# Sigmoid context attention, causal latent attention and one-hot routed experts with layer norms

A Trainium2 kernel in raw Bass, and a series of changes to it. Each change is traced through the code, then its result is given.

The class `Queues` keeps one instruction list per engine: `put` appends the waits an instruction needs and then the instruction, and, given a `sig`, returns a mark, a semaphore with the count it reaches; `play` emits each list in order. The context comes in blocks loaded in halves by the sync queue; the scalar engine copies each half to a rounded high part (`th`, `nh`), the vector engine subtracts to get the low part (`tl`, `nl`), and three matmul passes form keys, scores and values. `bank(i)` is one of eight PSUM banks of 512 fp32 columns, shared over time by many products. Later stages do layer norm, latent attention with a softmax, and two groups of four experts. Only marks order different engines; within the tensor queue, the Trainium skill's page "TensorE: Matmul & The Clock Gate" states that matmuls start and complete in program order.

## The inputs

The reference program's inputs, by name, type and shape:

~~~text
x: float32 [1, 256, 512]
ctx_1024: float32 [1, 25088, 512]
L0_xattn_Wq: float32 [128, 512]
L0_xattn_bq: float32 [128]
L0_xattn_Wk: float32 [128, 512]
L0_xattn_bk: float32 [128]
L0_xattn_Wv: float32 [512, 512]
L0_xattn_bv: float32 [512]
L0_attn_W_kv_down: float32 [512, 128]
L0_attn_W_k_up: float32 [128, 512]
L0_attn_W_v_up: float32 [128, 512]
L0_attn_W_q: float32 [512, 512]
L0_attn_W_q_rope: float32 [512, 32]
L0_attn_W_k_rope: float32 [128, 32]
L0_attn_W_o: float32 [512, 512]
L0_ffn_gate_w: float32 [8, 512]
L0_ffn_wg: float32 [8, 512, 128]
L0_ffn_wu: float32 [8, 512, 128]
L0_ffn_wd: float32 [8, 128, 512]
~~~

## The kernel

This version passes the check below. Parts that the changes do not touch are left out, as marked.

~~~python
from contextlib import ExitStack
import concourse.bass as bass
from concourse import mybir
ALU = mybir.AluOpType
ACT = mybir.ActivationFunctionType
F32 = mybir.dt.float32
F32R = mybir.dt.float32r
BF16 = mybir.dt.bfloat16
U32 = mybir.dt.uint32
AX_X = mybir.AxisListType.X
P = 128
T = 256
D = 512
TILE = 2048
EPS = 1e-5
class Queues:
    def __init__(self, nc, ctx):
        self.nc, self.ctx = nc, ctx
        self.lists = {e: [] for e in ("sync", "scalar", "vector", "gpsimd", "tensor")}
        self.sems, self.count, self.seen = {}, {}, {}
    def put(self, eng, fn, waits=(), sig=None, inc=1):
        for m in waits:
            sem, value = m
            if self.seen.get((eng, sem), 0) < value:
                self.seen[(eng, sem)] = value
                self.lists[eng].append(("wait", self.sems[sem], value))
        if sig is None:
            self.lists[eng].append(("do", fn, None, 0))
            return None
        if sig not in self.sems:
            self.sems[sig] = self.ctx.enter_context(self.nc.semaphore("s_" + sig))
            self.count[sig] = 0
        self.count[sig] += inc
        self.lists[eng].append(("do", fn, self.sems[sig], inc))
        return sig, self.count[sig]
    def dma(self, eng, dst, src, sig, waits=()):
        return self.put(eng, lambda e: e.dma_start(dst, src), waits, sig, 16)
    def play(self, eng, e):
        for item in self.lists[eng]:
            if item[0] == "wait":
                e.wait_ge(item[1], item[2])
            else:
                ins = item[1](e)
                if item[2] is not None:
                    ins.then_inc(item[2], item[3])
def program(nc, x, ctxn, ctxt, wkt, wqt, wvt, bqk, bv, kvd, kup, vup, wq, qrope, krope, wo, gate, wg, wu, wd,
            cossin, ident, mask, iota, out):
    NB = ctxn.shape[0] // D
    SC = 1.0 / float(P) ** 0.5
    with ExitStack() as ctx:
        q = Queues(nc, ctx)
        put, dma = q.put, q.dma
        def sb(name, shape, dt=F32):
            return ctx.enter_context(nc.sbuf_tensor(name, shape, dt))
        def several(name, n, shape, dt=F32):
            with ExitStack() as group:
                return [group.enter_context(nc.sbuf_tensor(f"{name}{i}", shape, dt)) for i in range(n)]
        def once(name, shape, dt=F32):
            with nc.sbuf_tensor(name, shape, dt) as t:
                return t
        ps = [ctx.enter_context(nc.psum_tensor(f"ps{i}", [P, 1024], F32)) for i in range(4)]
        def bank(i):
            return ps[i // 2][:, 512 * (i % 2):512 * (i % 2) + 512]
# ... lines 64 to 105 left out
        def sm(name, shape, dt=F32):
            return stream.enter_context(nc.sbuf_tensor(name, shape, dt))
        rawt = sm("rawt", [P, TILE])
        rawn = sm("rawn", [P, TILE])
        th = sm("th", [P, TILE], F32R)
        tl = sm("tl", [P, TILE], F32R)
        nh = [sm("nh0", [P, TILE], F32R)]
        raw1 = once("raw1", [P, TILE])
        nh.append(sm("nh1", [P, TILE], F32R))
        nl = [sm(f"nl{i}", [P, TILE], F32R) for i in range(2)]
        kph = sm("kph", [P, 512], F32R)
        kpl = sm("kpl", [P, 512], F32R)
        wk_s = sm("wk_s", [P, 512])
        wkh = sm("wkh", [P, 512], F32R)
        wkl = sm("wkl", [P, 512], F32R)
        qph = sm("qph", [P, T], F32R)
        qpl = sm("qpl", [P, T], F32R)
# ... lines 123 to 127 left out
        wq_s = proj.enter_context(nc.sbuf_tensor("wq_s", [P, 4, D], F32))
# ... lines 129 to 140 left out
        def sa(name, shape, dt=F32):
            return att.enter_context(nc.sbuf_tensor(name, shape, dt))
# ... lines 143 to 147 left out
        rt = rtx.enter_context(nc.sbuf_tensor("rt", [32, 6, T], F32))
# ... lines 149 to 158 left out
        DX = [dma("sync", x_s[:, r, :], xr[:, r, :], f"dx{r}") for r in range(2)]
        DWK = dma("scalar", wk_s[:], wkt, "dwk")
        DID = dma("scalar", id_s[:], ident, "did")
        wq0 = zf
        DBK = dma("scalar", bqk_s[:], bqk, "dbk")
        ctn = ctxn.rearrange("(b p j) d -> b p (j d)", p=P, j=4)
        HALF = (slice(0, TILE // 2), slice(TILE // 2, TILE))
        n_rd, t_rd, n_ld, t_ld = {}, {}, {}, {}
        wst = h_s[:].rearrange("p a b -> p (a b)")
        def raw_t(b):
            return raw1 if b == 1 else rawt
        def load_t(b, k):
            old = [] if b < 2 else t_rd[0, k] if b == 2 else t_rd[b - 1, k]
            t_ld[b, k] = dma("sync", raw_t(b)[:, HALF[k]], ctxt[b][:, HALF[k]], f"dt{k}{'b' if b == 1 else ''}", old)
        KW, KL = {}, {}
        def raw_n(b, k):
            return wst if (b, k) == (1, 1) else rawn[:, HALF[k]]
        def load_n(b, k):
            old = [] if b == 0 else hm if (b, k) == (1, 1) else n_rd[0, 1] if (b, k) == (2, 1) else n_rd[b - 1, k]
            n_ld[b, k] = dma("sync", raw_n(b, k), ctn[b][:, HALF[k]], "dn1b" if (b, k) == (1, 1) else f"dn{k}", old)
        for k in range(2):
            load_t(0, k)
        DWQ = dma("sync", wq0[:, 0:512], wqt, "dwq")
        load_n(0, 0)
        for k in range(2):
            load_t(1, k)
        load_n(0, 1)
        Th, Tl, Nh, Nl, KP, KPH, KPL, S, ZF, ZH, ZL, AV, ZA = ({} for _ in range(13))
        def split_t(b, k):
            n = HALF[k]
            free = [] if b == 0 else [KW[k], Tl[0, k]] if b == 1 else [KP[b - 1]]
            Th[b, k] = put("scalar", lambda e: e.activation(th[:, n], raw_t(b)[:, n], ACT.Copy), [t_ld[b, k], *free], "th")
            return lambda: split_tl(b, k)
        def split_tl(b, k):
            n = HALF[k]
            Tl[b, k] = put("vector", lambda e: e.tensor_tensor(tl[:, n], raw_t(b)[:, n], th[:, n], ALU.subtract),
                           [t_ld[b, k], Th[b, k]] + ([KL[k]] if b == 1 else []), "tl")
            t_rd[b, k] = [Th[b, k], Tl[b, k]]
            if b == 0:
                load_t(2, k)
            elif 2 <= b < NB - 1:
                load_t(b + 1, k)
        def split_n(b, k, later=False):
            n, s_ = HALF[k], b % 2
            av = [AV[b - 2]] if b >= 2 else [m for k_ in range(2) for m in t_rd[1, k_]] if b else []
            Nh[b, k] = put("scalar", lambda e: e.activation(nh[s_][:, n], raw_n(b, k), ACT.Copy), [n_ld[b, k]] + av, "nh")
            def low():
                Nl[b, k] = put("vector", lambda e: e.tensor_tensor(nl[s_][:, n], raw_n(b, k), nh[s_][:, n], ALU.subtract),
                               [n_ld[b, k], Nh[b, k]] + av, "nl")
                n_rd[b, k] = [Nh[b, k], Nl[b, k]]
                if (b, k) == (0, 1):
                    load_n(2, 1)
                elif b + 1 < NB and (b, k) != (1, 1):
                    load_n(b + 1, k)
            return low if later else low()
        WZ = put("gpsimd", lambda e: e.memset(wz[:], 0.0), (), "wz")
        for k in range(22):
            put("tensor", lambda e: e.matmul(bank(7), wz[:, 0:P], wz[:], start=True, stop=True), [WZ])
        Z0 = put("gpsimd", lambda e: e.memset(zacc[:], 0.0), (), "pz")
        ONE = put("gpsimd", lambda e: e.memset(one_s[:], 1.0), (), "pz")
        SQ0 = put("vector", lambda e: e.memset(sq[:], 1.0), (), "sq0")
        WARM = [put("scalar", lambda e: e.activation(sq[0:1, 1:2], sq[0:1, 0:1], ACT.Sqrt), [SQ0], "lnw")]
        WKH = put("scalar", lambda e: e.activation(wkh[:], wk_s[:], ACT.Copy), [DWK], "wkh")
        def stat(k, n=2):
            return st[:, k:k + n]
        mv = st[:, 12:16].rearrange("p (r k) -> p r k", r=2)
        m = None
        for r in range(2):
            m = put("vector", lambda e, r=r: e.bn_stats(st[:, 6 * r:6 * r + 6], x_s[:, r, :]), [DX[r]], "ln")
# ... lines 228 to 233 left out
        m = put("vector", lambda e: e.reciprocal(stat(26), stat(24)), [m], "ln")
        def first_keys(w, t, c, wait, opens=False, mark=None):
            n = slice(512 * c, 512 * c + 512)
            return put("tensor", lambda e: e.matmul(bank(0), w[:, c * P:(c + 1) * P], t[:, n], start=opens,
                                                    stop=mark == "kp"), wait, mark)
        def first_rows(r):
            h = put("vector", lambda e: e.tensor_scalar(h_s[:, r, :], x_s[:, r, :], mv[:, r, 0:1], stat(26 + r, 1),
                                                        ALU.subtract, ALU.mult), [m], "lnh")
            for k in range(4):
                f = put("tensor", lambda e, k=k: e.transpose(bank(6 + r)[:, k * P:(k + 1) * P],
                                                             h_s[:, r, k * P:(k + 1) * P], id_s[:]),
                        [h, DID], "lnt" if k == 3 else None)
            return f
        put("scalar", lambda e: e.activation(sq[0:1, 6:7], sq[0:1, 0:1], ACT.Sigmoid), [SQ0], "sgw")
        low_t = [split_t(0, k) for k in range(2)]
        hm = [first_rows(r) for r in range(2)]
        WK = put("vector", lambda e: e.tensor_tensor(wkl[:], wk_s[:], wkh[:], ALU.subtract), [WKH], "wkl")
        load_n(1, 1)
        low_t[0]()
        for k in range(2):
            for c in (2 * k, 2 * k + 1):
                first_keys(wkh, th, c, [WKH, Th[0, k]], opens=c == 0)
            for c in (2 * k, 2 * k + 1):
                KW[k] = first_keys(wkl, th, c, [WK], mark="kw" if c % 2 else None)
        for c in range(2):
            KL[0] = first_keys(wkh, tl, c, [Tl[0, 0]], mark="kl" if c else None)
        tp = [bank(6 + r).rearrange("p (c n) -> p c n", c=4) for r in range(2)]
        hm = [put("scalar", lambda e: e.activation(hT[:, :, 0:P], tp[0], ACT.Copy, scale=2.0), [hm[0]], "lne_a"),
              put("vector", lambda e: e.tensor_scalar(hT[:, :, P:T], tp[1], 2.0, None, ALU.mult), [hm[1]], "lne_v")]
        low_t[1]()
        for c in range(4):
            QP_PE = put("tensor", lambda e, c=c: e.matmul(bank(6)[:, 0:T], wq0[:, c * P:(c + 1) * P], hT[:, c, :],
                                                          start=(c == 0), stop=(c == 3)), hm + [DWQ], "qp" if c == 3 else None)
        for c in range(2, 4):
            KP[0] = KL[1] = first_keys(wkh, tl, c, [Tl[0, 1]], mark="kp" if c == 3 else None)
        EARLY = [(0, 0), (0, 1), (1, 0), (1, 1)]
        LATER = [(0, 2), (0, 3), (1, 2), (1, 3), (2, 0), (2, 1), (2, 2), (2, 3)]
        def keys(b, turns=None):
            for i, c in turns or [(i, c) for i in range(3) for c in range(4)]:
                w, t = [(wkh, th), (wkl, th), (wkh, tl)][i]
                old = [KPL[b - 2]] if b >= 2 and i == 0 else []
                wait = old + [WKH, WK, Tl[b, c // 2] if i == 2 else Th[b, c // 2]]
                KP[b] = put("tensor", lambda e, w=w, t=t, c=c, i=i: e.matmul(
                    bank(b % 2), w[:, c * P:(c + 1) * P], t[:, c * 512:(c + 1) * 512],
                    start=(i == 0 and c == 0), stop=(i == 2 and c == 3)), wait, "kp" if (i, c) == (2, 3) else None)
        def key_parts(b):
            KPH[b] = put("scalar", lambda e: e.activation(kph[:], bank(b % 2), ACT.Identity, bias=bqk_s[:, 1:2]),
                         [KP[b], DBK] + ([S[b - 1]] if b else []), "kph")
            KPL[b] = put("vector", lambda e: e.scalar_tensor_tensor(
                out=kpl[:], in0=bank(b % 2), scalar=bqk_s[:, 1:2], in1=kph[:],
                op0=ALU.add, op1=ALU.subtract), [KPH[b]], "kpl")
        def scores(b):
            turns = [(j, i) for j in range(4) for i in range(3)] if b else [(j, i) for i in range(3) for j in range(4)]
            for j, i in turns:
# ... lines 288 to 290 left out
                wait = [[KPH[b], QPH], [QP], [KPL[b]]][i] + [ZF[k] for k in (b - 1,) if k in ZF]
                m = put("tensor", lambda e, o=o, js=js, k=k, w=w, i=i, j=j: e.matmul(
                    o, k[:, js], w[:], start=(i == 0 and j % 2 == 0), stop=(i == 2 and j % 2 == 1)), wait,
                    "s" if (i == 2 and j % 2) else None)
# ... lines 295 to 297 left out
        def weights(b):
            for g in range(2):
                gs = slice(512 * g, 512 * g + 512)
                m = put("scalar", lambda e, g=g, gs=gs: e.activation(zf[:, gs], bank(2 + g), ACT.Sigmoid, scale=SC),
                        [S[b, g]] + ([ZL[b - 1], ZA[b - 1]] if b else [QP_PE]), "zf")
            ZF[b] = m
            av = [AV[b - 2]] if b >= 2 else []
            ZH[b] = put("scalar", lambda e: e.activation(zh[b % 2][:], zf[:], ACT.Copy), [ZF[b]] + av, "zh")
            ZL[b] = put("vector", lambda e: e.tensor_tensor(zl[b % 2][:], zf[:], zh[b % 2][:], ALU.subtract), [ZH[b]] + av, "zl")
        def weight_sum(b):
            ZA[b] = put("vector", lambda e: e.tensor_tensor(zacc[:], zacc[:], zf[:], ALU.add),
                        [ZF[b], Z0] + ([ZA[b - 1]] if b else []), "za")
        def values(b, js=range(4), rs=(0, 1), sig="av"):
# ... lines 311 to 319 left out
                for j in js:
                    turns += [(j, r, i) for i in (0, 2, 1) for r in rs] if j == 0 else \
                        [(j, r, i) for r in rs for i in range(3)]
            for j, r, i in turns:
                z, n = passes[i]
                nH, nL = Nh[b, j // 2], Nl[b, j // 2]
                wait = {0: [ZH[b], nH], 1: [ZL[b]], 2: [nL]}[i]
                AV[b] = put("tensor", lambda e, z=z, n=n, i=i, j=j, r=r: e.matmul(
                    bank(4 + r), z[:, j * T + r * P:j * T + r * P + P], n[:, j * D:(j + 1) * D],
                    start=(b == 0 and i == 0 and j == 0), stop=(b == NB - 1 and i == 2 and j == 3)),
                    wait, sig if (j, r, i) == (3, rs[-1], 2) else None)
            return AV[b]
        split_n(0, 0)
        low_1 = split_t(1, 0)
        QPH = put("scalar", lambda e: e.activation(qph[:], bank(6)[:, 0:T], ACT.Identity, bias=bqk_s[:, 0:1]),
                  [QP_PE, DBK], "qph")
        QP = put("vector", lambda e: e.scalar_tensor_tensor(
            out=qpl[:], in0=bank(6)[:, 0:T], scalar=bqk_s[:, 0:1], in1=qph[:], op0=ALU.add, op1=ALU.subtract),
            [QPH], "qpl")
        keys(1, EARLY)
        key_parts(0)
        low_1()
        split_t(1, 1)()
        late = [(kvd_s[:], kvd), (qr_s[:], qrope), (kr_s[:], krope), (kup_s[:], kup),
                (vup_s[:], vup), (gate_s[:], gate), (cs_s[:], cossin), (mk_s[:], mask), (io_s[:], iota), (bv_s[:], bv)]
        def flat(t):
            return t.rearrange("p a b -> p (a b)")
        ups = [tuple(flat(t[:, 2 * k:2 * k + 2]) for t in (wvt, wvh, wvl)) for k in range(2)]
        ups += [tuple(flat(t[:, c]) for t in m) for m in ((wg, wgh, wgl), (wu, wuh, wul)) for c in range(4)]
        UP, DUP = [], []
        def up_load(i):
            DUP.append(dma("sync", wst, ups[i][0], "dup", UP[-1:]))
        def up_split(i):
            _, hi, lo = ups[i]
            m = put("scalar", lambda e: e.activation(hi, wst, ACT.Copy), DUP[-1:], "uph")
            UP.append(put("vector", lambda e: e.tensor_tensor(lo, wst, hi, ALU.subtract), [m], "upl"))
        for b in range(NB):
            if b < NB - 1:
# ... lines 358 to 360 left out
                if b == 0:
                    split_n(0, 1)
                weight_sum(b)
                key_parts(b + 1)
                for k in range(2):
                    if b + 2 < NB:
                        split_t(b + 2, k)()
                for k in range(2):
                    split_n(b + 1, k)
                if b >= 2 and late:
                    LATE = dma("sync", *late.pop(0), "dlate")
# ... lines 372 to 377 left out
                if b == NB - 2:
                    DWO = dma("sync", wo_s[:], wo, "dwo", n_rd[NB - 1, 0] + n_rd[NB - 1, 1])
                    DWD = [dma("sync", wds[k][:], wd[:, 2 * k:2 * k + 2, :].rearrange("p a b -> p (a b)"), f"dwd{k}",
                               [KP[NB - 1]]) for k in range(2)]
            if b < NB - 2:
                values(b)
# ... lines 384 to 388 left out
        ZS = put("vector", lambda e: e.tensor_reduce(zsum[:], zacc[:].rearrange("p (j n) -> p n j", j=4), AX_X, ALU.add),
                 [ZA[last]], "zs")
        values(last - 1, (0, 1, 2), (1,))
        DONE = [values(last, rs=(0,), sig="av0")]
        values(last - 1, (3,), (1,))
        x1, y_s, yT = x_s, h_s, hT
        def half(r):
            return slice(r * P, r * P + P)
        def transposes(src, r, bk, wait, sig):
            for k in range(4):
                m = put("tensor", lambda e, k=k: e.transpose(bank(bk)[:, k * P:(k + 1) * P],
                                                             src[:, r, k * P:(k + 1) * P], id_s[:]),
                        wait, sig if k == 3 else None)
            return m
        def chunks(bk):
            return bank(bk).rearrange("p (c n) -> p c n", c=4)
        def table(fn):
            put("scalar", lambda e: e.activation(sq[0:1, 1:2], sq[0:1, 0:1], fn), [SQ0], None)
        def sum_out(r):
            return put("scalar", lambda e: e.activation(y_s[:, r, :], bank(4 + r), ACT.Copy), [DONE[r]], "ya")
        def sum_turned(r, bk, mark):
            hi = put("scalar", lambda e: e.activation(yTh[:, :, half(r)], chunks(bk), ACT.Copy), [mark], "yt_e")
            lo = put("vector", lambda e: e.tensor_tensor(yTl[:, :, half(r)], chunks(bk), yTh[:, :, half(r)], ALU.subtract),
                     [hi, ZS], "yt_l")
            return hi, lo
        def project_v(r, bk, wait):
            hi, lo = YT[r]
            for i, (t, w, mark) in enumerate(((yTh, wvh, hi), (yTh, wvl, hi), (yTl, wvh, lo))):
                for c in range(4):
                    m = put("tensor", lambda e, t=t, w=w, c=c, i=i: e.matmul(
                        bank(bk), t[:, c, half(r)], w[:, c, :], start=(i == 0 and c == 0), stop=(i == 2 and c == 3)),
                        [mark, UP[1], *wait], "xp" if (i, c) == (2, 3) else None)
            return m
        def split_o(k):
            n = slice(2 * k, 2 * k + 2)
            hi = put("scalar", lambda e: e.activation(flat(woh[:, n]), flat(wo_s[:, n]), ACT.Copy), [DWO], "woh")
            return lambda: put("vector", lambda e: e.tensor_tensor(flat(wol[:, n]), flat(wo_s[:, n]), flat(woh[:, n]),
                                                                   ALU.subtract), [hi], "wol")
        def col(r, k, n=1):
            return st[:, 32 * r + k:32 * r + k + n]
        def norm_stats(r, bk, wait):
            X = put("vector", lambda e: e.tensor_tensor(x1[:, r, :], bank(bk), x1[:, r, :], ALU.add), wait, "x1")
            m = put("vector", lambda e: e.bn_stats(col(r, 0, 6), x1[:, r, :]), [X], "ln")
            m = put("vector", lambda e: e.bn_aggr(col(r, 8, 2), col(r, 0, 6)), [m], "ln")
            m = put("vector", lambda e: e.tensor_scalar(col(r, 12), col(r, 9), EPS, None, ALU.add), [m], "ln")
            return X, put("scalar", lambda e: e.activation(col(r, 14), col(r, 12), ACT.Sqrt), [m], "lnq")
        def norm_rows(r, mark):
            m = put("vector", lambda e: e.reciprocal(col(r, 16), col(r, 14)), [mark], "ln")
            m = put("vector", lambda e: e.scalar_tensor_tensor(
                out=col(r, 18), in0=col(r, 12), scalar=col(r, 16), in1=col(r, 14), op0=ALU.mult, op1=ALU.add), [m], "ln")
            m = put("vector", lambda e: e.reciprocal(col(r, 20), col(r, 18)), [m], "ln")
            return put("vector", lambda e: e.tensor_scalar(h_s[:, r, :], x1[:, r, :], col(r, 8), col(r, 20),
                                                           ALU.subtract, ALU.mult), [m], "lnh")
        table(ACT.Sqrt)
        YA = sum_out(0)
        m = transposes(y_s, 0, 6, [YA], "yt")
        YT = [sum_turned(0, 6, m)]
# ... lines 446 to 449 left out
        XM = [project_v(0, 2, [ZF[last]])]
        low_o = [split_o(k) for k in range(2)]
        ZR = put("vector", lambda e: e.tensor_copy(zcol[:], bank(0)[:, 0:2]), [m], "zr")
        for r in range(2):
            XB = put("vector", lambda e, r=r: e.scalar_tensor_tensor(
# ... lines 455 to 460 left out
        YB = [put("scalar", lambda e, w=w: e.activation(y_s[:, 1, w], bank(5)[:, w], ACT.Copy), [DONE[1]], "ya")
              for w in (slice(0, T), slice(T, D))]
        HN = [norm_rows(0, RS[0])]
        for k in range(4):
            m = put("tensor", lambda e, k=k: e.transpose(bank(7)[:, k * P:(k + 1) * P], y_s[:, 1, k * P:(k + 1) * P],
                                                         id_s[:]), [YB[k // 2]], "yt" if k == 3 else None)
        n = transposes(h_s, 0, 0, [HN[0], ZR], "lnt")
        YT.append(sum_turned(1, 7, m))
        HT = [[put("vector", lambda e: e.tensor_scalar(hT[:, :, half(0)], chunks(0), 2.0, None, ALU.mult), [n], "lne_v")]]
        WOL = low_o[1]()
        XM.append(project_v(1, 3, []))
        def project(psum, weights_of, rows, wait, sig):
            for c in range(4):
                m = put("tensor", lambda e, c=c: e.matmul(psum, weights_of(c), hT[:, c, rows], start=(c == 0),
                                                          stop=(c == 3)), wait, sig if c == 3 else None)
            return m
        CKV, QR, KR, KT, VT = ({} for _ in range(5))
        def latents(r, b_c, b_q, b_k, b_v, wait):
            n = half(r)
            m = project(bank(b_c)[:, 0:P], lambda c: kvd_s[:, c, :], n, [*HT[r], *wait], "ck")
            CKV[r] = put("scalar", lambda e: e.activation(ckv[:, n], bank(b_c)[:, 0:P], ACT.Copy), [m], "ckv")
            QR[r] = project(bank(b_q)[:, 0:P], lambda c: qr_s[:, c, :], n, [X1[r], YT[1][0]], "qr")
            KR[r] = put("tensor", lambda e: e.matmul(bank(b_c)[:, 0:P], kr_s[:], ckv[:, n], start=True, stop=True),
                        [CKV[r]], "kr")
            for t in range(4):
                KT[r] = put("tensor", lambda e, t=t: e.matmul(bank(b_k)[:, P * t:P * t + P], kup_s[:, P * t:P * t + P],
                                                              ckv[:, n], start=(t == 0), stop=(t == 3)), [X1[r]],
                            "k" if t == 3 else None)
            values_up(r, b_v, 0)
        def values_up(r, b_v, k):
            w = slice(T * k, T * k + T)
            VT[r] = put("tensor", lambda e: e.matmul(bank(b_v)[:, w], ckv[:, half(r)], vup_s[:, w], start=k == 0, stop=k == 1),
                        [], "v" if k else None)
        ROT, KA, QA, VE = {}, {}, {}, {}
        def turned(which, r, bk, mark):
            n, k = half(r), 3 * which
            put("vector", lambda e: e.tensor_tensor(rt[:, k, n], bank(bk)[0:32, 0:P], cs_s[0:32, n], ALU.mult), [mark], "rt")
            m = put("vector", lambda e: e.tensor_tensor(rt[:, k + 1, n], bank(bk)[32:64, 0:P], cs_s[32:64, n], ALU.mult),
                    [], "rt")
            return put("vector", lambda e: e.tensor_tensor(rt[:, k + 2, n], rt[:, k, n], rt[:, k + 1, n], ALU.add), [m], "rt")
        def spread(which, r, dst, mark, u):
            n, k = half(r), 3 * which
            d, a = dst[64 * u + 32:64 * u + 64, :, n], rt[:, k + 2:k + 3, n].to_broadcast([32, 8, P])
            if u and r:
                m = put("scalar", lambda e: e.activation(d, a, ACT.Copy), [mark], "roa")
            else:
                m = put("vector", lambda e: e.tensor_copy(d, a), [mark], "ro")
            ROT.setdefault((which, r), []).append(m)
        def k_copies(r, bk, part=range(4)):
            src = bank(bk).rearrange("p (t n) -> p t n", t=4)
            for i in part:
                KA[r] = put("scalar", lambda e, i=i: e.activation(
                    ka[64 * (i % 2):64 * (i % 2) + 32, i // 2::2, half(r)], src[32 * i:32 * i + 32], ACT.Copy), [KT[r]], "ka")
        def q_copies(g, mark, src, slots):
            done = []
            for i in range(4):
                d, b = qa[64 * (i % 2):64 * (i % 2) + 32, slots(i), :], src[32 * i:32 * i + 32]
                if i % 2:
                    done.append(put("vector", lambda e, b=b, d=d: e.tensor_copy(d, b), [mark], "qav"))
                else:
                    done.append(put("scalar", lambda e, b=b, d=d: e.activation(d, b, ACT.Copy), [mark], "qaa"))
            QA[g] = done
        def query(t, o, wait):
            return project(o, lambda c: wq_s[:, c, P * t:P * t + P], slice(0, T), wait, "q")
        latents(0, 1, 2, 4, 6, [])
        X1[1], RS[1] = norm_stats(1, 3, [XM[1]])
        k_copies(0, 4, range(2))
        HN.append(norm_rows(1, RS[1]))
        m = [put("tensor", lambda e, k=k: e.transpose(bank(0 if k < 2 else 7)[:, k * P:(k + 1) * P],
                                                      h_s[:, 1, k * P:(k + 1) * P], id_s[:]),
                 [HN[1], *HT[0], *YT[1]], "lnt") for k in range(4)]
        values_up(0, 6, 1)
        HT.append([put("vector", lambda e: e.tensor_scalar(hT[:, 0:2, half(1)], chunks(0)[:, 0:2], 2.0, None, ALU.mult),
                       [m[1]], "lne_v"),
                   put("scalar", lambda e: e.activation(hT[:, 2:4, half(1)], chunks(7)[:, 2:4], ACT.Copy, scale=2.0),
                       [m[3]], "lne_a")])
        k_copies(0, 4, range(2, 4))
        f = turned(0, 0, 2, QR[0])
        spread(0, 0, qa, f, 0)
        spread(0, 0, qa, f, 1)
        latents(1, 5, 7, 3, 0, [YB[1]])
        values_up(1, 0, 1)
        VE[0] = put("scalar", lambda e: e.activation(v_s[:, 0, :], bank(6), ACT.Copy), [VT[0]], "ve_a")
        table(ACT.Exp)
        f = KT0 = turned(1, 0, 1, KR[0])
        spread(1, 0, ka, f, 0)
        spread(1, 0, ka, f, 1)
        k_copies(1, 3)
        query(0, bank(1)[:, 0:T], [KT0, *HT[1], DWQ2])
        QT = query(1, bank(1)[:, T:2 * T], [])
        f = turned(0, 1, 7, QR[1])
# ... lines 552 to 556 left out
        QT = query(2, bank(2)[:, 0:T], ROT[0, 0])
        VE[1] = put("scalar", lambda e: e.activation(v_s[:, 1, :], bank(0), ACT.Copy), [VT[1]], "ve_a")
        units = [(0, list(range(8))), (1, list(range(4))), (0, list(range(8, 16)))] + \
            [(1, list(range(4 * k, 4 * k + 4))) for k in range(1, 4)]
        NU = len(units)
        SB, TB = ((4, 6), (5, 7)), (0, 3)
        SS, NM, EX, TR, WT, PV, AE, RR = ({} for _ in range(8))
        def sbank(p, u):
            return bank(SB[p % 2][u])
        def a_scores(p):
# ... lines 567 to 570 left out
            for i, h in enumerate(heads):
                u, k = h % 2, i // 2
                rows = slice(64 * u, 64 * u + 64)
                put("tensor", lambda e, h=h, u=u, k=k, rows=rows, i=i: e.matmul(
                    sbank(p, u)[:, n * k:n * k + n], qa[rows, h // 2, half(qt)], ka[rows, h // 2, 0:n],
                    start=(i < 2), stop=False), wait + ([EX[p - 2, u]] if p >= 2 else []))
            c = 512 // n
            for u in range(2):
                o = sbank(p, u).rearrange("p (c n) -> p c n", c=c)[:, :, n - P:n]
                SS[p, u] = put("tensor", lambda e, o=o: e.matmul(
                    o, mk_s[:, 1, :], mk_s[:, 0:1, :].to_broadcast([P, c, P]), start=False, stop=True), [], "ss")
        def a_max(p, u):
            qt, heads = units[p]
            c, k = 4 // (qt + 1), 2 * p + u
            v = sbank(p, u).rearrange("p (c n) -> p c n", c=c)
            m = put("vector", lambda e: e.tensor_reduce(sm_s[:, k, 0:c], v, AX_X, ALU.max), [SS[p, u]], "mx")
            NM[p, u] = put("vector", lambda e: e.tensor_scalar(sm_s[:, k, 4:4 + c], sm_s[:, k, 0:c], -0.125, None,
                                                               ALU.mult), [m], "mx")
        def a_exp(p, u):
            qt, heads = units[p]
            n, k, w = P * (qt + 1), 2 * p + u, w_s[2 * (p % 2) + u]
            for c in range(512 // n):
                h = heads[u + 2 * c]
                EX[p, u] = put("scalar", lambda e, c=c, h=h: e.activation(
                    w[:, n * c:n * c + n], sbank(p, u)[:, n * c:n * c + n], ACT.Exp,
                    bias=sm_s[:, k, 4 + c:5 + c], scale=0.125, accum_out=esum[:, qt, h:h + 1]),
                    [NM[p, u]] + ([TR[p - 2, u]] if p >= 2 else []), "ex")
        def a_trans(p, u):
            for c in range(4):
                TR[p, u] = put("tensor", lambda e, c=c: e.transpose(
                    bank(TB[u])[:, c * P:c * P + P], w_s[2 * (p % 2) + u][:, c * P:c * P + P], id_s[:]),
                    [EX[p, u]] + ([WT[p - 1, u]] if p else [VE[1], KA[1]]) + ([RR[0]] if p == 4 else []),
                    "tr" if c == 3 else None)
        def a_evac(p, u, eng):
            wait = [TR[p, u]] + ([PV[p - 2]] if p >= 2 else [])
            dst = wT[2 * (p % 2) + u]
            if eng == "scalar":
                WT[p, u] = put("scalar", lambda e: e.activation(dst[:], bank(TB[u]), ACT.Copy), wait, "wta")
            else:
                WT[p, u] = put("vector", lambda e: e.tensor_copy(dst[:], bank(TB[u])), wait, "wtv")
# ... lines 611 to 623 left out
        def a_sums(qt):
            m = put("vector", lambda e: e.reciprocal(einv[:, qt, :], esum[:, qt, :]),
                    [EX[p, u] for p in range(NU) if units[p][0] == qt for u in range(2)], "rc")
            return put("vector", lambda e: e.tensor_copy(
                eexp, einv[:, qt, :].rearrange("p (h o) -> p h o", o=1).to_broadcast([P, 16, 32])),
                [m] + ([RR[0]] if qt else []), "rc")
        def a_spread(qt, bk, wait):
            for t in range(4):
                f = put("tensor", lambda e, t=t: e.matmul(
                    bank(bk)[:, P * t:P * t + P], eexp[:, 4 * t:4 * t + 4, :].rearrange("p h o -> p (h o)"), id_s[:],
                    start=(t == 0), stop=(t == 3)), wait, "rr" if t == 3 else None)
            return f
        def a_spread_out(qt, bk, mark):
            RR[qt] = put("scalar", lambda e: e.activation(rr, bank(bk), ACT.Copy), [mark] + ([AE[0]] if qt else []), "rr_s")
        AH, AL = {}, {}
        def a_norm(qt):
            src = bank(1 + qt).rearrange("p (t n) -> p t n", t=4)
            r4 = rr[:].rearrange("p (t n) -> p t n", t=4)
            n = half(qt)
            done = [RR[qt]] + [PV[p] for p in range(NU) if units[p][0] == qt]
            AH[qt] = put("vector", lambda e: e.tensor_tensor(aTh[:, :, n], src, r4, ALU.mult), done, "ah")
            def rest():
                AE[qt] = put("vector", lambda e: e.tensor_tensor(aT[:, :, n], src, r4, ALU.mult), [], "ae")
                AL[qt] = put("vector", lambda e: e.tensor_tensor(aTl[:, :, n], aT[:, :, n], aTh[:, :, n], ALU.subtract),
                             [AE[qt]], "al")
            return rest
        def project_o(r, bk, wait):
            n = half(r)
            for i, (t, w, mark) in enumerate(((aTh, woh, AH[r]), (aTh, wol, AH[r]), (aTl, woh, AL[r]))):
                for c in range(4):
                    m = put("tensor", lambda e, t=t, w=w, c=c, i=i: e.matmul(
                        bank(bk), t[:, c, n], w[:, c, :], start=(i == 0 and c == 0), stop=(i == 2 and c == 3)),
                        [mark, WOL, *wait],
                        "wo" if (i, c) == (2, 3) else None)
            return m
        def turns(p):
            a_trans(p, 0)
            a_trans(p, 1)
        def maxima(p):
            a_max(p, 0)
            a_max(p, 1)
        def exps(p):
            a_exp(p, 0)
            a_exp(p, 1)
# ... lines 668 to 671 left out
        QT = query(3, bank(1)[:, 0:T], QA[0])
# ... lines 673 to 713 left out
        XO = [project_o(0, 6, [EX[4, 1]])]
# ... lines 715 to 726 left out
        HP, LG, OH = {}, {}, {}
        def norm_turn(r, bk, wait):
            return transposes(h_s, r, bk, [HN[r], *wait], "lnt")
        def norm_parts(r, bk, m):
            n, t = half(r), chunks(bk)
            hi = put("scalar", lambda e: e.activation(hTh[:, :, n], t, ACT.Copy, scale=2.0), [m], "lne_h")
            lo = put("vector", lambda e: e.scalar_tensor_tensor(
                out=hTl[:, :, n], in0=t, scalar=2.0, in1=hTh[:, :, n], op0=ALU.mult, op1=ALU.subtract), [hi], "lne_l")
            full = put("scalar", lambda e: e.activation(hT[:, :, n], t, ACT.Copy, scale=2.0), [lo], "lne_a")
            HP[r] = [lo, full]
        def logits(r, bk, wait):
            for c in range(4):
                m = put("tensor", lambda e, c=c: e.matmul(bank(bk)[:, 0:8], hT[:, c, half(r)], gate_s[:, c, :],
                                                          start=(c == 0), stop=(c == 3)), [*HP[r], *wait],
                        "lg" if c == 3 else None)
            LG[r] = put("vector", lambda e: e.tensor_copy(lg[:, r, :], bank(bk)[:, 0:8]), [m], "gt")
            a = put("vector", lambda e: e.max(mx[:, r, :], lg[:, r, :]), [LG[r]], "gt")
            a = put("vector", lambda e: e.max_index(ix[:, r, :], mx[:, r, :], lg[:, r, :]), [a], "gt")
            a = put("vector", lambda e: e.tensor_copy(ixf[:, r:r + 1], ix[:, r, 0:1]), [a], "gt")
            OH[r] = put("vector", lambda e: e.tensor_scalar(oh[:, r, :], io_s[:], ixf[:, r:r + 1], None, ALU.is_equal),
                        [a], "gt")
        GU, GM, SQR, IT, TI, ITH, ITL, WD = ({} for _ in range(8))
        UB, IB = ((5, 7), (4, 0)), (3, 6)
        def experts_up(r, k, j, wait):
            wh, wl = ((wgh, wgl), (wuh, wul))[j]
            n = 0
            for c in range(4):
                for w, h in ((wh, hTh), (wl, hTh), (wh, hTl)):
                    n += 1
                    GU[r, k, j] = put("tensor", lambda e, w=w, h=h, c=c, n=n: e.matmul(
                        bank(UB[k][j]), h[:, c, half(r)], w[:, c, 4 * k:4 * k + 4, :].rearrange("p a b -> p (a b)"),
                        start=(n == 1), stop=(n == 12)), [HP[r][0], UP[-1], *wait], "gu" if n == 12 else None)
        def square(r, k):
            mask = oh[:, r, 4 * k:4 * k + 4].rearrange("p (e o) -> p e o", o=1).to_broadcast([P, 4, P])
            old = [IT[r - 1, k]] if r else []
            GM[r, k] = put("vector", lambda e: e.scalar_tensor_tensor(
                out=gm[k][:].rearrange("p (e n) -> p e n", e=4), in0=bank(UB[k][0]).rearrange("p (e n) -> p e n", e=4),
                scalar=0.0, in1=mask, op0=ALU.max, op1=ALU.mult), [GU[r, k, 0], OH[r]] + old, "gm")
            SQR[r, k] = put("scalar", lambda e: e.activation(g2[k][:], gm[k][:], ACT.Square), [GM[r, k]] + old, "g2")
        def inter(r, k):
            IT[r, k] = put("vector", lambda e: e.tensor_tensor(it[k][:], bank(UB[k][1]), g2[k][:], ALU.mult),
                           [SQR[r, k], GU[r, k, 1]] + ([TI[r - 1, k]] if r else []), "it")
        def turn(r, k, wait):
            for c in range(4):
                TI[r, k] = put("tensor", lambda e, c=c: e.transpose(bank(IB[k])[:, c * P:c * P + P],
                                                                    it[k][:, c * P:c * P + P], id_s[:]),
                               [IT[r, k], *wait] + ([ITL[r - 1, k]] if r else []), "ti" if c == 3 else None)
            old = [WD[r - 1, k]] if r else []
            ITH[r, k] = put("scalar", lambda e: e.activation(ith[k][:], bank(IB[k]), ACT.Copy), [TI[r, k]] + old, "ith")
            ITL[r, k] = put("vector", lambda e: e.tensor_tensor(itl[k][:], bank(IB[k]), ith[k][:], ALU.subtract),
                            [ITH[r, k]] + old, "itl")
        def down(r, k, wait, b=None, cols=slice(0, D), mark="wd"):
            o = bank(1 + r) if b is None else bank(b)[:, 0:T]
            for i in range(4):
                e_ = 4 * k + i
                n = half(i)
                for j, (t, w) in enumerate(((ith, wdh), (ith, wdl), (itl, wdh))):
                    m = put("tensor", lambda e, t=t, w=w, n=n, j=j, e_=e_: e.matmul(
                        o, t[k][:, n], w[:, e_, cols], start=(e_ == 0 and j == 0), stop=(e_ == 7 and j == 2)),
                        [ITH[r, k], ITL[r, k], WDP[e_ // 2], *wait], mark if (i, j) == (3, 2) else None)
            WD[r, k] = m
            return m
        WDP = []
        def down_part(k):
            n = slice(2 * k, 2 * k + 2)
            h_, l_ = (t[:, n].rearrange("p a b -> p (a b)") for t in (wdh, wdl))
            m = put("scalar", lambda e: e.activation(h_, wds[k % 2][:], ACT.Copy), [DWD[k], XO[1]], "wdh")
            WDP.append(put("vector", lambda e: e.tensor_tensor(l_, wds[k % 2][:], h_, ALU.subtract), [m], "wdl"))
            if k < 2:
                DWD.append(dma("sync", wds[k][:], wd[:, 2 * k + 4:2 * k + 6, :].rearrange("p a b -> p (a b)"),
                               f"dwd{k}", [WDP[k]]))
        outr = out.rearrange("a (r p) d -> p (a r) d", p=P)
        def store(r, mark, b, cols):
            m = put("vector", lambda e: e.tensor_tensor(o_s[:, r, cols], b, x1[:, r, cols], ALU.add), [mark], "o")
            return dma("sync", outr[:, r, cols], o_s[:, r, cols], "dout", [m])
# ... lines 802 to 840 left out
        for b, cols, _ in sides:
            OUT = store(1, down(1, 1, [], b, cols), bank(b)[:, 0:T], cols)
# ... lines 843 to 845 left out
        def _(e):
            q.play("sync", e)
        @block.scalar
        def _(e):
            q.play("scalar", e)
        @block.vector
        def _(e):
            q.play("vector", e)
        @block.gpsimd
        def _(e):
            q.play("gpsimd", e)
        @block.tensor
        def _(e):
            q.play("tensor", e)
def kernel(**inputs):
# ... lines 861 to 866 left out
    def chunked(w):
        return c(w.reshape(4, P, -1).transpose(1, 0, 2))
# ... lines 869 to 871 left out
    def swapped(w):
        s = np.concatenate([w[:, 16:], w[:, :16]], 1)
        return np.concatenate([w, s, w, s], 1)
# ... lines 875 to 879 left out
    arrays = {
# ... lines 881 to 902 left out
        "iota": c(np.tile(np.arange(8, dtype=np.float32), (P, 1))),
# ... lines 904 to 906 left out
    for name, a in arrays.items():
        feed[f"in_{name}"] = a
        args.append(nc.dram_tensor(f"in_{name}", a.shape, mybir.dt.from_np(a.dtype), kind="ExternalInput").ap())
    args.append(nc.dram_tensor("out_0", (1, T, D), F32, kind="ExternalOutput").ap())
# ... lines 911 to 914 left out
~~~

## The check

Each version is built for the chip and then run in the instruction-level simulator with its race detector on. The run must end, and the outputs must be finite and agree with the reference within bounds. A version can fail by a data race (a PSUM bank conflict among them), a semaphore race, a deadlock, NaN or inf, wrong values, a read of memory that it has not written, or a refusal by the build. The simulator fills memory that was never written with NaN and refuses most reads of bytes that still belong to an earlier tile.

## Change 1, to the kernel above

~~~diff
--- before.py
+++ after.py
@@ -170,7 +170,7 @@
         def load_t(b, k):
             old = [] if b < 2 else t_rd[0, k] if b == 2 else t_rd[b - 1, k]
             t_ld[b, k] = dma("sync", raw_t(b)[:, HALF[k]], ctxt[b][:, HALF[k]], f"dt{k}{'b' if b == 1 else ''}", old)
-        KW, KL = {}, {}
+        KW = {}
         def raw_n(b, k):
             return wst if (b, k) == (1, 1) else rawn[:, HALF[k]]
         def load_n(b, k):
@@ -186,13 +186,13 @@
         Th, Tl, Nh, Nl, KP, KPH, KPL, S, ZF, ZH, ZL, AV, ZA = ({} for _ in range(13))
         def split_t(b, k):
             n = HALF[k]
-            free = [] if b == 0 else [KW[k], Tl[0, k]] if b == 1 else [KP[b - 1]]
+            free = [] if b == 0 else [KW[0], Tl[0, k]] if b == 1 else [KP[b - 1]]
             Th[b, k] = put("scalar", lambda e: e.activation(th[:, n], raw_t(b)[:, n], ACT.Copy), [t_ld[b, k], *free], "th")
             return lambda: split_tl(b, k)
         def split_tl(b, k):
             n = HALF[k]
             Tl[b, k] = put("vector", lambda e: e.tensor_tensor(tl[:, n], raw_t(b)[:, n], th[:, n], ALU.subtract),
-                           [t_ld[b, k], Th[b, k]] + ([KL[k]] if b == 1 else []), "tl")
+                           [t_ld[b, k], Th[b, k]] + ([KP[0]] if b == 1 else []), "tl")
             t_rd[b, k] = [Th[b, k], Tl[b, k]]
             if b == 0:
                 load_t(2, k)
@@ -212,7 +212,7 @@
                     load_n(b + 1, k)
             return low if later else low()
         WZ = put("gpsimd", lambda e: e.memset(wz[:], 0.0), (), "wz")
-        for k in range(22):
+        for k in range(14):
             put("tensor", lambda e: e.matmul(bank(7), wz[:, 0:P], wz[:], start=True, stop=True), [WZ])
         Z0 = put("gpsimd", lambda e: e.memset(zacc[:], 0.0), (), "pz")
         ONE = put("gpsimd", lambda e: e.memset(one_s[:], 1.0), (), "pz")
@@ -244,28 +244,30 @@
                                                              h_s[:, r, k * P:(k + 1) * P], id_s[:]),
                         [h, DID], "lnt" if k == 3 else None)
             return f
-        put("scalar", lambda e: e.activation(sq[0:1, 6:7], sq[0:1, 0:1], ACT.Sigmoid), [SQ0], "sgw")
         low_t = [split_t(0, k) for k in range(2)]
-        hm = [first_rows(r) for r in range(2)]
+        hm = [first_rows(0)]
+        for c in range(2):
+            first_keys(wkh, th, c, [WKH, Th[0, 0]], opens=c == 0)
+        hm.append(first_rows(1))
         WK = put("vector", lambda e: e.tensor_tensor(wkl[:], wk_s[:], wkh[:], ALU.subtract), [WKH], "wkl")
+        for c in range(2):
+            first_keys(wkl, th, c, [WK])
         load_n(1, 1)
-        low_t[0]()
-        for k in range(2):
-            for c in (2 * k, 2 * k + 1):
-                first_keys(wkh, th, c, [WKH, Th[0, k]], opens=c == 0)
-            for c in (2 * k, 2 * k + 1):
-                KW[k] = first_keys(wkl, th, c, [WK], mark="kw" if c % 2 else None)
-        for c in range(2):
-            KL[0] = first_keys(wkh, tl, c, [Tl[0, 0]], mark="kl" if c else None)
         tp = [bank(6 + r).rearrange("p (c n) -> p c n", c=4) for r in range(2)]
         hm = [put("scalar", lambda e: e.activation(hT[:, :, 0:P], tp[0], ACT.Copy, scale=2.0), [hm[0]], "lne_a"),
               put("vector", lambda e: e.tensor_scalar(hT[:, :, P:T], tp[1], 2.0, None, ALU.mult), [hm[1]], "lne_v")]
-        low_t[1]()
+        put("scalar", lambda e: e.activation(sq[0:1, 6:7], sq[0:1, 0:1], ACT.Sigmoid), [SQ0], "sgw")
+        for low in low_t:
+            low()
         for c in range(4):
             QP_PE = put("tensor", lambda e, c=c: e.matmul(bank(6)[:, 0:T], wq0[:, c * P:(c + 1) * P], hT[:, c, :],
                                                           start=(c == 0), stop=(c == 3)), hm + [DWQ], "qp" if c == 3 else None)
         for c in range(2, 4):
-            KP[0] = KL[1] = first_keys(wkh, tl, c, [Tl[0, 1]], mark="kp" if c == 3 else None)
+            first_keys(wkh, th, c, [Th[0, 1]])
+        for c in range(2, 4):
+            KW[0] = first_keys(wkl, th, c, [], mark="kw" if c == 3 else None)
+        for c in range(4):
+            KP[0] = first_keys(wkh, tl, c, [Tl[0, c // 2]], mark="kp" if c == 3 else None)
         EARLY = [(0, 0), (0, 1), (1, 0), (1, 1)]
         LATER = [(0, 2), (0, 3), (1, 2), (1, 3), (2, 0), (2, 1), (2, 2), (2, 3)]
         def keys(b, turns=None):
@@ -329,16 +331,16 @@
                     start=(b == 0 and i == 0 and j == 0), stop=(b == NB - 1 and i == 2 and j == 3)),
                     wait, sig if (j, r, i) == (3, rs[-1], 2) else None)
             return AV[b]
-        split_n(0, 0)
-        low_1 = split_t(1, 0)
+        low_n = split_n(0, 0, later=True)
         QPH = put("scalar", lambda e: e.activation(qph[:], bank(6)[:, 0:T], ACT.Identity, bias=bqk_s[:, 0:1]),
                   [QP_PE, DBK], "qph")
         QP = put("vector", lambda e: e.scalar_tensor_tensor(
             out=qpl[:], in0=bank(6)[:, 0:T], scalar=bqk_s[:, 0:1], in1=qph[:], op0=ALU.add, op1=ALU.subtract),
             [QPH], "qpl")
+        low_n()
+        split_t(1, 0)()
         keys(1, EARLY)
         key_parts(0)
-        low_1()
         split_t(1, 1)()
         late = [(kvd_s[:], kvd), (qr_s[:], qrope), (kr_s[:], krope), (kup_s[:], kup),
                 (vup_s[:], vup), (gate_s[:], gate), (cs_s[:], cossin), (mk_s[:], mask), (io_s[:], iota), (bv_s[:], bv)]
~~~

The change interleaves first_keys with first_rows, defers part of the key matmuls and low splits, keeps one KW mark in place of KW[k], waits for KP[0] in place of KL[k], and issues 14 warm-up matmuls. Two things are to be checked: whether KW[0] and KP[0] cover every first_keys read of th and tl before split_t(1, k) rewrites them, and whether load_n(1, 1) overwrites h_s only after both first_rows transposes.

Twelve `first_keys` matmuls stand in the tensor queue. Eight read th, and the eighth (`wkl`, chunk 3) carries `mark="kw"`; the last four read tl, and the final one carries `mark="kp"`. Matmuls complete in program order, so `kw` at 1 means that all eight reads of th are over, and `kp` at 1 that all four reads of tl are. `split_t(1, k)` waits for `[KW[0], Tl[0, k]]`, the second entry being the subtract that reads th, and `split_tl(1, k)` waits for `KP[0]`. Both halves are held.

`load_n(1, 1)` writes wst, a view of h_s, and takes `hm` as `old`. At that call `hm` holds `first_rows(0)` and the mark added by `hm.append(first_rows(1))`, which are `lnt` at 1 and 2, each counted by a row's fourth transpose. The rebinding of `hm` to the `lne_a` and `lne_v` marks comes below. Each transpose has itself waited for the `lnh` write of its row, so the transfer starts after both writes and all eight reads of h_s.

Verdict: it passes the check.

Result: the version passed the check.

## Change 2, to the kernel above

~~~diff
--- before.py
+++ after.py
@@ -179,14 +179,14 @@
         for k in range(2):
             load_t(0, k)
         DWQ = dma("sync", wq0[:, 0:512], wqt, "dwq")
-        load_n(0, 0)
         for k in range(2):
             load_t(1, k)
-        load_n(0, 1)
+        for k in range(2):
+            load_n(0, k)
         Th, Tl, Nh, Nl, KP, KPH, KPL, S, ZF, ZH, ZL, AV, ZA = ({} for _ in range(13))
         def split_t(b, k):
             n = HALF[k]
-            free = [] if b == 0 else [KW[k], Tl[0, k]] if b == 1 else [KP[b - 1]]
+            free = [] if b == 0 else [KW[0], Tl[0, k]] if b == 1 else [KP[b - 1]]
             Th[b, k] = put("scalar", lambda e: e.activation(th[:, n], raw_t(b)[:, n], ACT.Copy), [t_ld[b, k], *free], "th")
             return lambda: split_tl(b, k)
         def split_tl(b, k):
~~~

The change issues both load_n(0, k) transfers after the load_t(1, k) transfers and makes split_t(1, k) wait on KW[0] for either half. Two things are to be checked: whether the second half of th is rewritten only after the wkl matmuls on chunks 2 and 3 have read it, and whether every reader of rawn and raw1 waits on its own transfer's semaphore.

`KW[0]` is `kw` at 1, counted by `wkl` on chunk 1; `wkl` on chunks 2 and 3 ends with `kw` at 2, which `split_t(1, 1)` does not wait for. Its activation is put on the scalar queue behind `QPH`, which waits for `QP_PE`, and behind `key_parts(0)`, whose `kph` activation waits for `KP[0]`. The Trainium skill's PSUM page calls the ScalarE queue strict FIFO, so the activation cannot start before those waits have passed. The `qp` and `kp` matmuls stand behind `wkl` on chunk 3 in the tensor queue, and matmuls complete in program order. The second half of th has therefore been read; the first half is covered by `kw` at 1 itself.

The loads at the start have an empty `old`, so their order adds no wait. `load_n(0, k)` counts `dn0` or `dn1` to 16, and `split_n(0, k)` waits for `n_ld[0, k]`. `load_t(1, k)` counts `dt0b` or `dt1b`, and both parts of `split_t(1, k)` wait for `t_ld[1, k]`. No two of these transfers share a semaphore, so each reader waits for its own data.

Verdict: it passes the check.

Result: the version passed the check.

## Change 3, to the kernel above

~~~diff
--- before.py
+++ after.py
@@ -260,7 +260,9 @@
         tp = [bank(6 + r).rearrange("p (c n) -> p c n", c=4) for r in range(2)]
         hm = [put("scalar", lambda e: e.activation(hT[:, :, 0:P], tp[0], ACT.Copy, scale=2.0), [hm[0]], "lne_a"),
               put("vector", lambda e: e.tensor_scalar(hT[:, :, P:T], tp[1], 2.0, None, ALU.mult), [hm[1]], "lne_v")]
-        low_t[1]()
+        put("scalar", lambda e: e.activation(sq[0:1, 6:7], sq[0:1, 0:1], ACT.Sigmoid), [SQ0], "sgw")
+        for low in low_t:
+            low()
         for c in range(4):
             QP_PE = put("tensor", lambda e, c=c: e.matmul(bank(6)[:, 0:T], wq0[:, c * P:(c + 1) * P], hT[:, c, :],
                                                           start=(c == 0), stop=(c == 3)), hm + [DWQ], "qp" if c == 3 else None)
~~~

The change adds a second Sigmoid activation on sq and replaces the call low_t[1]() by a loop over low_t, while the earlier call low_t[0]() stays. Two things are to be checked: whether each split_tl(0, 0) reads rawt before a load_t(2, 0) transfer overwrites it, and whether each write of the first half of tl is ordered against the first_keys matmuls reading it.

The early `low_t[0]()` puts a subtract that brings `tl` to 1, and `load_t(2, 0)` waits only for that count and `Th[0, 0]`. The loop calls `low_t[0]` again: its subtract reads the same half of rawt, waiting for `t_ld[0, 0]` and `Th[0, 0]` alone, so the transfer of block 2 can overwrite it. It also rewrites the first half of tl without waiting for `KL[0]`, whose matmuls the first write released. Both places are open.

The added activation is met before them. It writes `sq[0:1, 6:7]`, which the activation above `low_t` already wrote with mark `"sgw"`. Both name `[SQ0]`, already seen by the scalar queue, so the second gets no wait, and no printed line waits for `sgw`. The `lne_a` ahead waits for `lnt` at 1, which rests on `m` and `DID`, both put before the first Sigmoid. Issue order alone does not show the first write complete when the second is issued, and no wait or drain between them does: the two writes race. The repeated subtract stands later, behind `lne_v`, which needs `lnt` at 2. On a chip the sq pair stores one value twice, harmlessly; the repeated subtract could do harm.

Verdict: it fails with a data race.

Result: the version failed with a data race.

~~~text
RaceCondition: Single-core race (core 0)
WRITE(sq) without proper synchronization with prior op WRITE(sq) which is Activation instruction #7, but this WRITE is only synchronized with Activation instructions through #6.
Prior Instruction I-698 : ACT Activation out=[dt.float32@sq_set+6:[[8, 1], [1, 1]]] in=[dt.float32@sq_set:[[8, 1], [1, 1]], 0, 1, 0] func=ActivationFunctionType.Sigmoid  update:S[s_sgw]++1
Current Instruction I-705 : ACT Activation out=[dt.float32@sq_set+6:[[8, 1], [1, 1]]] in=[dt.float32@sq_set:[[8, 1], [1, 1]], 0, 1, 0] func=ActivationFunctionType.Sigmoid  update:S[s_sgw]++1
~~~
